# A change to a kernel

A Trainium2 kernel in raw Bass. Each change is traced through the code before it is run; then its result is given, and at the end why.

## The inputs

From the reference program:

~~~python
kernel_name = 'mk_xattn_ffn_d4_seqx_r8_94c0ba'
~~~

The reference program's inputs, by name, type and shape:

~~~text
x: float32 [32, 64, 128]
ctx_1024: float32 [32, 64, 128]
L0_xattn_ln1_g: float32 [128]
L0_xattn_ln1_b: float32 [128]
L0_xattn_ln2_g: float32 [128]
L0_xattn_ln2_b: float32 [128]
L0_xattn_Wq: float32 [128, 1024]
L0_xattn_Wkv: float32 [128, 2048]
L0_xattn_Wo: float32 [1024, 128]
L0_ffn_ln_gamma: float32 [128]
L0_ffn_ln_beta: float32 [128]
L0_ffn_fc1_q: int32 [128, 512]
L0_ffn_fc1_scales: float32 [1, 512]
L0_ffn_fc1_bias: float32 [512]
L0_ffn_fc2_q: int32 [512, 128]
L0_ffn_fc2_scales: float32 [4, 128]
L0_ffn_fc2_bias: float32 [128]
L1_xattn_Wq: float32 [128, 128]
L1_xattn_bq: float32 [128]
L1_xattn_Wk: float32 [128, 128]
L1_xattn_bk: float32 [128]
L1_xattn_Wv: float32 [128, 128]
L1_xattn_bv: float32 [128]
L1_xattn_Wo: float32 [128, 128]
L1_xattn_bo: float32 [128]
L1_ffn_w_r1: float32 [128, 32]
L1_ffn_b_r1: float32 [32]
L1_ffn_w_r2: float32 [32, 8]
L1_ffn_b_r2: float32 [8]
L1_ffn_w_h1: float32 [128, 32]
L1_ffn_b_h1: float32 [32]
L1_ffn_w_h2: float32 [32, 1]
L1_ffn_b_h2: float32 [1]
L1_ffn_expert_w1: float32 [8, 256, 64]
L1_ffn_expert_b1: float32 [8, 64]
L1_ffn_expert_w2: float32 [8, 64, 384]
L1_ffn_expert_b2: float32 [8, 384]
L1_ffn_w_s1: float32 [256, 64]
L1_ffn_b_s1: float32 [64]
L1_ffn_w_s2: float32 [64, 384]
L1_ffn_b_s2: float32 [384]
L1_ffn_shared_weight: float32 []
L1_ffn_w_f1: float32 [128, 256]
L1_ffn_b_f1: float32 [256]
L1_ffn_w_f2: float32 [256, 128]
L1_ffn_b_f2: float32 [128]
L1_ffn_integration_weight: float32 [128]
L1_ffn_mu: float32 [128]
L2_xattn_Wq: float32 [128, 128]
L2_xattn_bq: float32 [128]
L2_xattn_Wk: float32 [128, 128]
L2_xattn_bk: float32 [128]
L2_xattn_Wv: float32 [128, 128]
L2_xattn_bv: float32 [128]
L2_xattn_Wo: float32 [128, 128]
L2_xattn_bo: float32 [128]
L2_ffn_W_in: float32 [128, 512]
L2_ffn_b_in: float32 [512]
L2_ffn_W_out: float32 [512, 128]
L2_ffn_b_out: float32 [128]
L3_xattn_Wq: float32 [128, 128]
L3_xattn_bq: float32 [128]
L3_xattn_Wk: float32 [128, 128]
L3_xattn_bk: float32 [128]
L3_xattn_Wv: float32 [128, 128]
L3_xattn_bv: float32 [128]
L3_xattn_Wo: float32 [128, 128]
L3_xattn_bo: float32 [128]
L3_ffn_gate_w: float32 [8, 128]
L3_ffn_weight: float32 [8, 128, 128]
~~~

## The kernel

This version passes the check below. Parts that the changes do not touch are left out, as marked.

~~~python
from contextlib import ExitStack
import numpy as np
import concourse.bass as bass
from concourse import mybir
F32 = mybir.dt.float32
BF16 = mybir.dt.bfloat16
I32 = mybir.dt.int32
U32 = mybir.dt.uint32
ALU = mybir.AluOpType
ACT = mybir.ActivationFunctionType
AX = mybir.AxisListType
B, S, D = 32, 64, 128
P = 128
TILES = B * S // P
BANKS = 8
# ... lines 16 to 19 left out
DH2 = D // H2
# ... lines 21 to 51 left out
        for fills, job, n, k in jobs:
# ... lines 53 to 57 left out
        self.at, self.banks, self.per_pair = {}, banks or {}, None
    def bank(self, job, t):
        b = self.banks[job]
        return b[t.n] if isinstance(b, dict) else b[t.n % 2]
    def before(self, job, t, more=0):
# ... lines 63 to 68 left out
    at, n = {}, 0
    for name, width in parts:
        at[name] = (n, width)
# ... lines 72 to 94 left out
def build(nc, A, out, stop=99):
    banks = Banks()
    ctx = ExitStack()
    with ctx:
        def sb(name, shape, dt=F32):
            return ctx.enter_context(nc.sbuf_tensor(name, shape, dt))
# ... lines 101 to 107 left out
        cT = sb("cT", [P, B * S])
# ... lines 109 to 120 left out
        def col(table, at, name, i=0, n=1):
# ... lines 122 to 136 left out
        twiceb = sb("twiceb", [P, P], BF16)
        m1b = sb("m1b", [P, P], BF16)
        m23b = sb("m23b", [P, 2, 512], BF16)
# ... lines 140 to 175 left out
        psum = ctx.enter_context(nc.psum_tensor("psum", [P, BANKS, 512], F32))
        def ps(k, n=512, m=0):
            return psum[:, k, m:m + n]
        full = [sem(f"bank_full{k}") for k in range(BANKS)]
        free = [sem(f"bank_free{k}") for k in range(BANKS)]
        def fill(pe, plan, job, t):
            pe.wait_ge(free[plan.bank(job, t)], plan.before(job, t, 1))
# ... lines 183 to 193 left out
        LOADS = [("w0qk0", *half_qk(0)), ("x_tok", x_tok[:, 0:EARLY], A["x_tok"][:, 0:EARLY]), ("ident", const[:, 0:P], A["const"][:, 0:P]),
# ... lines 195 to 197 left out
                 ("w0q", w0q[:, :, :], A["w0q"]), ("cT", cT[:, :], A["cT"]), ("wa", wa[:, :], A["wa"]),
# ... lines 199 to 207 left out
        def sp_load_be2(sp):
# ... lines 209 to 212 left out
            sel = A["const"][0:E, slice(CONST["sel"][0], CONST["sel"][0] + EC * P)].rearrange("e (c h k) -> e c h k", c=EC, h=2)
# ... lines 214 to 221 left out
        def sp_load_w1f(sp):
            def put(name, src, rows=slice(0, P), a=0, width=None):
# ... lines 224 to 235 left out
            low, high = slice(0, HE), slice(HE, P)
# ... lines 237 to 302 left out
        def act_setup_rest(act):
            nc.scalar.activation(dv("tanh"), vec("shared"), ACT.Tanh, scale=0.5).then_inc(sw_tanh, 1)
            for n, scale in enumerate((D ** -0.5, DH2 ** -0.5, DH2 ** -0.5)):
# ... lines 306 to 309 left out
        def dve_setup(dve):
            have(dve, "const")
            nc.vector.tensor_copy(identb[:, :], ident)
            for r in (slice(0, S), slice(S, P)):
                nc.vector.tensor_copy(twiceb[r, :].rearrange("p (b k) -> p b k", b=2), ident[r, r].unsqueeze(1).to_broadcast((S, 2, S)))
            nc.vector.tensor_copy(m1b[:, :], mat(const, CONST, "m1"))
            for n in range(2):
                m = nc.vector.tensor_copy(m23b[:, n, :].rearrange("p (h k) -> p h k", k=S),
# ... lines 318 to 411 left out
        class Tail:
            def __init__(self, plan, bias, double=False, affine=None, ready=None, job="lnt", norm=None):
# ... lines 414 to 496 left out
        FRONT_BANKS = {"h": 5, "qk": 4, "s0a": 0, "s0b": 1, "s1a": 2, "s1b": 3, "s": 5, "v": 7, "fo": 6, "out": 4, "q0": 5, "q1": 6, "q2": 7, "pt": 4,
                       "t0a": 0, "t0b": 1, "key": 5, "lat": 7, "lnt": 6, "u0a": 4, "u0b": 5, "att": 1, "l1": 6, "t1a": 2, "t1b": 3, "q3": 0,
# ... lines 499 to 501 left out
        FRONT_PE = [("h", 8), ("qk", 9), ("score", 4), ("as", 9), ("fo", 8), ("out", 5), ("queries", 3), ("pt", 9), ("turn0", 4), ("key", 3),
                    ("lat", 2), ("lnt", 7), ("u0", 4), ("att", 9), ("l1", 8), ("turn1", 4), ("q3", 3), ("l2", 10), ("u1", 4), ("ou", 9)]
        FRONT_ACT = [("h", 8), ("qk", 9), ("exp0", 4), ("e1", 9), ("exp1", 4), ("pt", 9), ("turn0", 4), ("key", 3), ("lat", 2), ("lnt", 7),
                     ("u0", 4), ("l1", 8), ("turn1", 4), ("l2", 10), ("u1", 4)]
        FRONT_DVE = [("add2", 10), ("max0", 4), ("silu", 8), ("max1", 4), ("as", 9), ("own", 0), ("ctx", 1), ("add1", 8), ("again", 6), ("inv0", 4),
                     ("p", 9), ("add0", 5), ("inv1", 4), ("queries", 3), ("apply", 0), ("apply2", 10), ("turn0", 4), ("apply1", 8), ("ctx apply", 1),
                     ("att", 9), ("apply0", 5), ("again apply", 6), ("turn1", 4), ("q3", 3)]
        FRONT_POOL = [("root2", 10), ("own", 0), ("ctx", 1), ("root1", 8), ("again", 6), ("probs0", 4), ("root0", 5), ("probs1", 4), ("bias0", 6),
# ... lines 510 to 555 left out
        def wgt(n, w):
            return mat(wa, WA, f"a{n}{w}")
# ... lines 558 to 594 left out
        def front_pe(pe, kind, n_tile):
# ... lines 596 to 605 left out
            if kind == "qk":
                k = a0.bank("qk", t)
                if t.n == 0:
                    have(pe, "wa", "cT")
                    pe.wait_ge(consts_ready, 1)
                fill(pe, a0, "qk", t)
                nc.tensor.matmul(ps(k, P, P), wgt(1, "k"), cols(cT, t), start=True, stop=True)
                lnT_of(pe, tail_f0, t)
                nc.tensor.matmul(ps(k, P), wgt(1, "q"), cols(lnT, t), start=True, stop=True).then_inc(full[k], 1)
# ... lines 615 to 628 left out
            if kind == "as":
# ... lines 630 to 632 left out
                stored(pe, a0, "qk", t)
# ... lines 634 to 636 left out
                nc.tensor.matmul(ps(k, P), cols(cT, t), wgt(1, "v"), start=True, stop=True).then_inc(full[k], 1)
# ... lines 638 to 686 left out
            if kind == "lnt":
# ... lines 688 to 709 left out
            if kind == "ou":
# ... lines 711 to 713 left out
                nc.tensor.matmul(ps(k, D), y1[u], wgt(1, "o"), start=True, stop=True).then_inc(full[k], 1)
# ... lines 715 to 725 left out
        def front_act(act, kind, n_tile):
# ... lines 727 to 739 left out
            if kind == "qk":
                u, k = a1_slot(t), a0.bank("qk", t)
                if t.n == 0:
                    act.wait_ge(bqs_ready, 3)
                filled(act, a0, "qk", t)
# ... lines 745 to 777 left out
            if kind == "lnt":
# ... lines 779 to 814 left out
        def largest(dve, t, b):
            filled(dve, a0, f"s{b}a", t)
            filled(dve, a0, f"s{b}b", t)
            nc.vector.tensor_reduce(negmax0[:, b, :], psum[:, 2 * b:2 * b + 2, :].rearrange("p a (g k) -> p (a g) k", g=4),
# ... lines 819 to 824 left out
        def front_dve(dve, kind, n_tile):
# ... lines 826 to 843 left out
            if kind == "own":
# ... lines 845 to 899 left out
        def probs(pool, t, b):
            pool.wait_ge(a0_rsum, t.times(2, b + 1))
            for half in range(2):
                g = slice(4 * half, 4 * half + 4)
                pool.tensor_tensor(p0[:, b, g, :], e0[:, b, g, :], rsum0[:, b, g].unsqueeze(2).to_broadcast((P, 4, P)),
                                   ALU.mult).then_inc(a0_probs, 1)
        def front_pool(pool, kind, n_tile):
# ... lines 907 to 909 left out
            if kind == "own":
# ... lines 911 to 960 left out
        def front_dve_run(dve):
            for step in range(FULL_STEPS):
# ... lines 963 to 965 left out
                if step == FIRST_SCORES:
                    first = ("own", "ctx", "max0", "max1", "inv0", "queries")
# ... lines 968 to 983 left out
        SIDE = {"A": slice(0, HE), "B": slice(HE, P)}
        def turns():
            return [((0, 0), None, 1, None), ((1, 0), (0, 0), None, None), ((0, 1), (1, 0), None, None), ((1, 1), (0, 1), 2, None),
                    ((2, 0), (1, 1), 3, 0), ((3, 0), (2, 0), None, 1), ((2, 1), (3, 0), None, None), ((3, 1), (2, 1), None, None)]
        def pe_turn(new, old, routed, ended):
            def at(kind, arg=None):
                return [(kind, *new, arg)]
            def of(kind):
                return [(kind, *old, None)] if old else []
            first = [] if new[0] or new[1] else [("R", 0, 0, None)]
            order = first + (at("O") if new[1] == 0 and new[0] else []) + at("H", 0) + at("H", 1)
            order += [("L", 0, 0, None)] + at("H", 2) + at("H", 3) + at("H", "s") + [("R", 1, 0, None)] + at("O") if first else []
            if new[1] == 0:
                order += at("M", "A0") + at("M", "B0")
                order += (at("H", 2) if not first else []) + at("M", "A1") + (at("H", 3) if not first else []) + at("M", "B1")
                order += (at("H", "s") if not first else []) + at("M", "A2") + at("M", "B2") + at("M", "AB")
            else:
                order += at("H", 2) + at("H", 3) + at("H", "s")
            order += of("F") + ([("L" if first else "R", routed, 0, None)] if routed else []) + at("B", BETA) + at("X", BETA)
            order += [("L", routed, 0, None)] if routed and not first else []
            order += [("Z", ended, 1, None)] if ended is not None else []
            if new[1] == 0:
                order += of("ha") + of("G") + at("W") + at("B", GATE) + at("X", GATE)
            else:
                order += at("B", GATE) + at("X", GATE) + of("ha") + of("G") + at("B", ALPHA) + at("X", ALPHA)
            return order
        def scaled_by_act(c, it):
            return it != c % 2 and (c, it) != (N1 - 2, 1)
        def act_turn(new, old, routed, ended):
            def at(kind, arg=None):
                return [(kind, *new, arg)]
            def of(kind):
                return [(kind, *old, None)] if old else []
            first = [] if new[0] or new[1] else [("R", 0, 0, None)]
            if new[1] == 0:
                order = first + (at("O") if new[0] else []) + at("H", 0) + at("H", 1) + at("M", "A0") + at("M", "B0") + at("H", 2) + at("M", "A1")
                order += at("H", 3) + at("M", "B1") + at("H", "s") + at("M", "A2") + at("M", "B2") + at("M", "AB")
            else:
                order = at("H", 0) + at("H", 1) + at("H", 2) + at("H", 3) + at("H", "s")
            order += of("F") + ([("R", routed, 0, None)] if routed and not first else []) + at("C", BETA)
            routing = [("K", routed, 0, None)] if routed and not first else []
            if new[1] == 0:
                order += of("ha") + at("D") + at("W") + routing + at("C", GATE)
            else:
                order += at("D") + routing + at("C", GATE) + of("ha") + (of("G") if scaled_by_act(*old) else []) + at("C", ALPHA)
            return order
        def dve_turn(new, old, routed, ended):
            def at(kind, arg=None):
                return [(kind, *new, arg)]
            def of(kind):
                return [(kind, *old, None)] if old else []
            first = [] if new[0] or new[1] else [("L", 0, 0, None), ("K", 0, 0, None)]
            order = first
            for m in MASKS:
                order = order + at("M", m)
            if old and old[1] == 0:
                order += of("V")
            order += [("L", 1, 0, None), ("K", 1, 0, None)] if first else []
            order += at("err") + at("clamp") + ([("L", routed, 0, None)] if routed and not first else [])
            routing = [("K", routed, 0, None)] if routed and not first else []
            if new[1] == 0:
                order += of("G") + ([("Z", ended, 1, None)] if ended is not None else []) + at("S") + routing + at("U") + at("E")
            else:
                order += at("S") + routing + of("G") + at("U") + at("E") + at("P")
            return order
        LAST, PREV = N1 - 1, N1 - 2
        def of_last(kind, arg=None):
            return (kind, LAST, 1, arg)
        def of_prev(kind):
            return (kind, PREV, 1, None)
        PE_END = [of_last("B", BETA), of_last("X", BETA), ("lnt0", 0), ("lnt0", 1), of_last("B", GATE), of_last("X", GATE),
                  ("lnt0", 2), ("lnt0", 3), of_last("B", ALPHA), of_last("X", ALPHA), of_prev("ha"), of_prev("G"), ("qk", 0), ("qk", 1),
                  ("s", 0), ("v", 0), of_last("F"), ("v", 1), of_last("ha"), ("s", 1), ("qk", 2), of_last("G"), ("lnt0", 4), of_prev("Z"),
                  ("t", 0), ("qk", 3), of_last("Z")]
        ACT_END = [of_last("C", BETA), ("lnt0", 0), ("lnt0", 1), of_last("D"), ("lnt0", 2), ("lnt0", 3), of_last("C", GATE),
                   of_last("C", ALPHA), of_prev("ha"), ("qk", 0), ("qk", 1), ("v", 0), of_last("F"), ("v", 1), of_last("ha"), ("exp table", 0),
                   ("qk", 2), ("s", 0), ("lnt0", 4), ("t", 0), ("qk", 3), ("s", 1)]
        DVE_END = [of_last("err"), ("own", 0), ("own", 1), ("apply", 0), ("apply", 1), ("own", 2), ("own", 3), of_last("clamp"), ("apply", 2),
                   ("apply", 3), ("own", 4), of_last("S"), ("apply", 4), of_last("U"), of_last("E"), of_last("P"), ("max", 0), ("s", 0), of_prev("G"),
                   ("max", 1), ("s", 1), ("own", 5), of_prev("Z"), of_last("G"), ("apply", 5), of_last("Z")]
        POOL_END = [("root", 0), ("root", 1), ("own", 0), ("own", 1), ("root", 2), ("root", 3), ("own", 2), ("own", 3), ("root", 4), ("own", 4), ("km", 0), ("km", 1),
                    ("km", 2), ("root", 5), ("own", 5), ("km", 3)]
# ... lines 1066 to 1073 stand in the diff
        DRAIN_PE = [("lnt", 11), ("K", 0), ("av", 14), ("ot", 13), ("v", 15), ("t", 15), ("out", 13), ("lnt", 12), ("ot", 14), ("av", 15), ("out", 14),
                    ("ot", 15), ("out", 15), ("lnt", 13), ("K", 1), ("lnt", 14), ("V", 0), ("lnt", 15)]
        DRAIN_ACT = [("lnt", 11), ("ot", 13), ("v", 15), ("t", 15), ("ot", 14), ("Kh", 0), ("lnt", 12), ("Kh", 1), ("ot", 15), ("Kh", 2), ("lnt", 13),
                     ("Kh", 3), ("lnt", 14), ("Kh", 4), ("lnt", 15)]
        DRAIN_DVE = [("tail", 12), ("rsum", 14), ("av", 14), ("add", 13), ("stats", 13), ("largest", 0), ("rsum", 15), ("av", 15), ("add", 14),
                     ("stats", 14), ("tail", 13), ("add", 15), ("stats", 15), ("tail", 14), ("largest", 1), ("tail", 15), ("largest", 2)]
        DRAIN_BANKS = {("K", 0): 7, ("av", 14): 1, ("ot", 13): 3, ("out", 13): 3, ("lnt", 12): 0, ("ot", 14): 6, ("out", 14): 6, ("av", 15): 2, ("K", 1): 1,
                       ("ot", 15): 3, ("lnt", 13): 0, ("out", 15): 3, ("V", 0): 5, ("lnt", 14): 0, ("lnt", 15): 0}
        def drained(order, drain):
            rest = [x for x in drain if x[0] not in ("K", "V", "Kh", "largest")]
            at = order.index(rest[0])
            assert sorted(order[at:]) == sorted(rest), (order[at:], rest)
            return order[:at] + drain
        def att_steps(order, done=()):
            return [x for step in range(TILES + ATT_LAST) for x in ((kind, step - lag) for kind, lag in order)
                    if 0 <= x[1] < TILES and x not in done]
        def att_plain(order):
            return att_steps([(kind, lag) for kind, lag in order if kind not in ("lnt0", "own", "apply", "root")])
        def att_outputs(kind):
            return {"s": ["s0", "s1", "s2", "s3"], "t": ["t1", "t0"]}.get(kind, [kind])
        def outputs(x):
            kind, c, it, arg = x
            if kind == "H":
                return [f"h{it}{arg}"]
            if kind == "M":
                return [f"m{it}{arg}"]
            if kind == "B":
                return [f"c{it}A{arg}", f"c{it}B{arg}"]
            if kind == "X":
                return [f"c{it}s{p}" for p in shared_parts(it, arg)]
            return {"R": ["rh"], "L": ["lg"], "O": ["oh"], "W": ["cwA", "cwB"], "Z": ["xo"], "F": [f"hh{it}", f"f1{it}0", f"f1{it}1"],
                    "ha": [f"ha{it}"], "G": [f"f2{it}"]}[kind]
        def shared_parts(it, p):
            return {BETA: (BETA, GATE), GATE: (ALPHA,) if it else (), ALPHA: ()}[p]
        def front(kind, n):
            return ("front", kind, n)
        def of_first(kind, arg=None):
            return (kind, 0, 0, arg)
        PE_MIX = [front("qk", 11), front("h", 12), front("as", 11), of_first("R"), front("out", 15), of_first("H", 0), front("lnt", 13),
                  front("fo", 12), of_first("H", 1), front("pt", 11), of_first("L"), of_first("H", 2), front("att", 11), front("h", 13),
                  of_first("H", 3), front("l1", 12), front("ou", 11), of_first("H", "s"), front("l2", 10), front("lnt", 14), ("R", 1, 0, None),
                  front("fo", 13), of_first("O"), front("h", 14), of_first("M", "A0"), of_first("M", "B0"), front("l1", 13),
                  of_first("M", "A1"), of_first("M", "B1"), front("lnt", 15), of_first("M", "A2"), front("l2", 11), of_first("M", "B2"),
                  ("L", 1, 0, None), of_first("M", "AB"), front("fo", 14), front("h", 15), of_first("B", BETA), front("l1", 14),
                  of_first("X", BETA), front("qk", 12), of_first("W"), front("fo", 15), front("as", 12), of_first("B", GATE),
                  of_first("X", GATE), front("l1", 15)]
        ACT_MIX = [front("qk", 11), front("h", 12), front("lnt", 13), front("e1", 11), ("gelu table", 0), of_first("R"), of_first("H", 0),
                   front("pt", 11), of_first("H", 1), of_first("K"), of_first("H", 2), front("h", 13), of_first("H", 3), front("l1", 12),
                   front("l2", 10), front("lnt", 14), of_first("H", "s"), of_first("O"), ("R", 1, 0, None), front("h", 14), of_first("M", "A0"), of_first("M", "B0"), front("l1", 13),
                   of_first("M", "A1"), of_first("M", "B1"), front("lnt", 15), of_first("M", "A2"), front("l2", 11), of_first("M", "B2"),
                   of_first("M", "AB"), front("h", 15), ("K", 1, 0, None), front("l1", 14), of_first("C", BETA), front("qk", 12),
                   of_first("D", 12), of_first("W"), of_first("C", GATE), front("l1", 15)]
        DVE_MIX = [front("add2", 10), front("as", 11), front("silu", 12), front("add0", 15), front("apply2", 10), front("p", 11),
                   front("add1", 12), front("again", 14), front("apply0", 15), front("apply1", 12), of_first("L"), front("again apply", 14),
                   front("att", 11), of_first("K"), front("silu", 13), front("again", 15), front("add2", 11), front("add1", 13),
                   front("again apply", 15), front("apply1", 13), front("apply2", 11), of_first("M", "A0"), front("silu", 14), of_first("M", "B0"),
                   of_first("M", "A1"), of_first("M", "B1"), of_first("M", "A2"), front("add1", 14), of_first("M", "B2"),
                   of_first("M", "AB"), ("L", 1, 0, None), front("apply1", 14), of_first("err"), front("silu", 15), ("K", 1, 0, None),
                   of_first("clamp"), front("as", 12), front("add1", 15), of_first("S"), front("apply1", 15), of_first("U"), front("p", 12),
                   of_first("E")]
        POOL_MIX = [("clear", 0), ("root2", 10), ("bias0", 14), ("root0", 15), ("root1", 12), ("again", 14), ("bias1", 12), ("again", 15),
                    ("root1", 13), ("bias0", 15), ("root2", 11), ("bias1", 13), ("root1", 14), ("bias1", 14), ("root1", 15), ("bias1", 15),
                    ("root2", 12), ("root2", 13), ("root2", 14), ("root2", 15)]
        LATE_TILES = {(1, 0): 13, (0, 1): 14, (1, 1): 15, (2, 0): 16}
        def put(order, new, at):
            out = []
            for x in order:
                out += [x]
                out += [front(kind, n) for after, kind, n in at if (x[:3] == (after[0], *new) and x[3] == after[1]) or after == x]
            return out
        def with_late(order, new, engine):
            n = LATE_TILES.get(new)
            if n is None:
                return order
            old = n - 1
            of_old = next((x[1:3] for x in order if x[0] == "F"), (0, 0))
            at = {"pe": [(("H", 1), "pt", old), (("H", 2) if new[1] else ("M", "B0"), "att", old), (("H", "s") if new[1] else ("M", "AB"), "ou", old), (("B", BETA), "l2", old),
                         (("X", BETA), "qk", n), (("G", *of_old, None) if new[1] == 0 else ("B", GATE), "as", n)],
                  "act": [(("H", 1), "pt", old), (("F", *of_old, None), "l2", old), (("C", BETA), "qk", n)],
                  "dve": [(("M", "B0" if new[1] else "A0"), "att", old), (("M", "A2"), "add2", old), (("M", "AB"), "apply2", old), (("clamp", None), "as", n),
# ... lines 1154 to 1171 left out
        a2_pe, a2_act, a2_dve, a2_pool = (att_steps(order, done) for order, done in (
            (ATT_PE, pe_order), (ATT_ACT, act_order), (ATT_DVE, dve_order), (ATT_POOL, POOL_END)))
# ... lines 1174 to 1220 left out
        def w1(name, a=0, b=None, rows_=slice(0, P)):
# ... lines 1222 to 1234 left out
        def f1_pe(pe, x):
# ... lines 1236 to 1247 left out
            if kind == "L":
                k = start("lg")
                stored(pe, f1, "rh", t)
                for i in range(TC):
                    m = nc.tensor.matmul(ps(k, E, E * i), f1_rb[:, n, i * P:(i + 1) * P], w1("r2", rows_=slice(0, 32)), start=True, stop=True)
                m.then_inc(full[k], 1)
            if kind == "O":
                k = start("oh")
                pe.wait_ge(f1_onehot[n], nth(c, 1, 1))
                bank = psum[0:96, k, :].bitcast(BF16)
# ... lines 1258 to 1322 left out
        def f1_act(act, x):
# ... lines 1324 to 1328 left out
            if kind == "R":
                k = take("rh")
                nc.scalar.activation(f1_rb[:, n, :], psum[0:32, k, :], ACT.Gelu, bias=vec("b_r1")[0:32, :]).then_inc(free[k], 1)
# ... lines 1332 to 1334 left out
            if kind == "O":
                k = take("oh")
                nc.scalar.activation(f1_ohT[:, n, :], psum[0:96, k, :].bitcast(BF16)[:, 0:C1], ACT.Copy).then_inc(free[k], 1)
# ... lines 1338 to 1373 left out
            if kind == "F":
                k, r = take(f"hh{it}"), SIDE["B"]
                nc.scalar.activation(f1_bb[r, n, 0, :], psum[r, k, :], ACT.Gelu, bias=col(v1f, VECS, "b_h1")[r, :]).then_inc(free[k], 1)
# ... lines 1377 to 1387 left out
        def f1_dve(dve, x, chain):
# ... lines 1389 to 1478 left out
            if kind == "P":
                for i, parts in ((slice(0, 1), "s"), (slice(1, 3), "AB")):
# ... lines 1481 to 1551 left out
        pool_parts.append(f1_pool_run)
        pe_parts.append(f1_pe_run)
        act_parts.append(f1_act_run)
        dve_parts.append(f1_dve_run)
        def f1_over(eng):
            for c in range(N1 - 2, N1):
                stored(eng, f1, "xo", At(c))
        def sp_load_later(sp):
            f1_over(sp)
            for name, dst, src in LATER:
                sp.dma_start(dst, src).then_inc(loaded[name], 16)
        sp_parts.append(sp_load_later)
        HALF = H2 // 2
        QUAD = H2 // 4
        used["n"] = ARENA - (2 * 2 * HALF * 18 + HALF + QUAD)
        Vx = carve(2 * 2 * HALF * 18).rearrange("p (u g c) -> p u g c", u=2, c=18)
        head8 = carve(HALF)
        head4 = carve(QUAD)
        a_cleared, a_half, a_built = sem("a_cleared"), sem("a_half"), sem("a_built")
        v3 = w0[:, NW3F + 8:NW3F + 8 + B * S]
        km3 = [x.rearrange("p (i b h k) -> p i b h k", i=TC, b=2, h=QUAD) for x in (
            sclA[:, :, :].rearrange("p h d -> p (h d)"), prjB[:, :, :].rearrange("p h d -> p (h d)"), ctx_tok[:, :], w1f[:, 0:B * S])]
        bk3 = sb("bk3", [P, QUAD])
        v3_built = sem("v3_built")
        ahead = {}
        last_tiles = {}
        def form_keys(pe, plan, job, at, c):
            k = plan.bank(job, at)
            fill(pe, plan, job, at)
            nc.tensor.matmul(ps(k), wgt(3, "k"), cT[:, c * C1:(c + 1) * C1], start=True, stop=True).then_inc(full[k], 1)
        def form_values(pe, plan, job, at, c):
            k = plan.bank(job, at)
            fill(pe, plan, job, at)
            for i in range(TC):
                for b in range(2):
                    for r in range(2):
                        w = wgt(3, "v").rearrange("p (g q c) -> p g q c", q=2, c=DH2)[:, :, r, :]
                        x = cT[:, c * C1 + i * P + b * S:c * C1 + i * P + (b + 1) * S]
                        m = nc.tensor.matmul(psum[r * S:(r + 1) * S, k, i * P + b * S:i * P + (b + 1) * S], x, w, start=True, stop=True)
            m.then_inc(full[k], 1)
        def keep_keys(act, c, pieces=range(4)):
            plan, job, at = ahead["K", c]
            k = plan.bank(job, at)
            filled(act, plan, job, at)
            if c == 0:
                act.wait_ge(a_half, 3)
            for h in pieces:
                m = nc.scalar.activation(km3[c][:, :, :, h, :], ps(k).rearrange("p (i b k) -> p i b k", i=TC, b=2), ACT.Identity,
                                         bias=bk3[:, h:h + 1], scale=head4[:, h:h + 1])
                if h == QUAD - 1:
                    m.then_inc(free[k], 1)
        def keep_values(act, c):
            plan, job, at = ahead["V", c]
            k = plan.bank(job, at)
            filled(act, plan, job, at)
            nc.scalar.activation(v3[:, c * C1:(c + 1) * C1], ps(k), ACT.Copy).then_inc(free[k], 1)
        def kept(eng, what, t):
            stored(eng, *ahead[what, t.n // TC])
        def attention(n, before, bias, own=None):
            late = own is not None
            a = f1 if late else a3
            if late:
                before = Tail(a, own, job="lnt0", norm=normF)
            tail = Tail(a, bias, norm=normA if late else normE)
            used["n"] = 10 * C1 if late else 21 * C1
            km = carve(2 * 2 * QUAD * S).rearrange("p (u b h k) -> p u b h k", u=2, b=2, h=QUAD)
            qT2 = carve(2 * P).rearrange("p (u q) -> p u q", u=2)
            e2 = carve(2 * H2 * S).rearrange("p (u h k) -> p u h k", u=2, h=H2)
            pT2 = carve(2 * HALF * P).rearrange("p (u g q) -> p u g q", u=2, g=HALF)
            o2 = carve(2 * D).rearrange("p (u d) -> p u d", u=2)
            oT2 = carve(P)
            rs2 = carve(2 * H2).rearrange("p (u h) -> p u h", u=2)
            max2 = carve(2 * H2).rearrange("p (u h) -> p u h", u=2)
            kT2 = carve(2 * P).rearrange("p (u k) -> p u k", u=2) if late else None
            assert used["n"] <= (24 * C1 if late else ARENA - (2 * 2 * HALF * 18 + HALF + QUAD)), used
            spread, maxed, exped, inverted = (sem(f"a{n}_{x}") for x in ("spread", "max", "exp", "rsum"))
            def on_pe(pe, kind, n_tile):
                t = At(n_tile)
                if (kind, n, n_tile) in ATT_CLOCK:
                    fill(pe, a, kind, t)
# ... lines 1632 to 1641 stand in the diff
                    else:
                        pe.wait_ge(spread, t.times(1, 1))
                    keys = km3[t.n // TC][:, t.n % TC, :, :, :] if n == 3 else km[:, u, :, :, :]
                    for i in range(4):
                        r, k = slice(i * 32, (i + 1) * 32), a.bank(f"s{i}", t)
                        for b in range(2):
                            m = nc.tensor.matmul(psum[b * S:(b + 1) * S, k, 0:QUAD * S], qT2[r, u, b * S:(b + 1) * S],
                                                 keys[r, b, :, :].rearrange("p h k -> p (h k)"), start=False, stop=True)
                        m.then_inc(full[k], 1)
                if kind == "K":
                    form_keys(pe, a, "K", t, t.n)
                if kind == "V":
                    form_values(pe, a, "V", t, t.n)
                if kind == "lnt":
                    tail.turn(pe, t)
                if kind == "v":
# ... lines 1658 to 1667 stand in the diff
                    fill(pe, a, "ot", t)
                    stored(pe, a, "av", t)
                    nc.tensor.transpose(ps(k, P), o2[:, t.n % 2, :], ident).then_inc(full[k], 1)
                if kind == "t":
                    pe.wait_ge(exped, t.times(1, 1))
                    for i in (1, 0):
                        k = a.bank(f"t{i}", t)
                        fill(pe, a, f"t{i}", t)
                        for j in range(4):
                            h = i * HALF + 2 * j
                            m = nc.tensor.transpose(ps(k, P, j * P), e2[:, t.n % 2, h:h + 2, :].rearrange("p h k -> p (h k)"), ident)
                        m.then_inc(full[k], 1)
                if kind == "out":
                    k = a.bank("out", t)
                    fill(pe, a, "out", t)
                    stored(pe, a, "ot", t)
                    nc.tensor.matmul(ps(k, D), oT2, wgt(n, "o"), start=True, stop=True).then_inc(full[k], 1)
                if kind == "av":
                    u, k = t.n % 2, a.bank("av", t)
                    fill(pe, a, "av", t)
                    if n == 3:
                        pe.wait_ge(v3_built, t.n + 1)
                    else:
                        stored(pe, a, "v", t)
                    for i in range(2):
                        stored(pe, a, f"t{i}", t)
                    for g in range(HALF):
                        for b in range(2):
                            for q in (slice(b * S, b * S + 32), slice(b * S + 32, (b + 1) * S)):
                                m = nc.tensor.matmul(psum[q, k, g * 18:(g + 1) * 18], pT2[:, u, g, q], Vx[:, u, b * HALF + g, :],
                                                     start=True, stop=True)
                    m.then_inc(full[k], 1)
                if kind == "qk":
                    k = a.bank("qk", t)
                    if t.n == 0:
                        have(pe, "cT")
                    fill(pe, a, "qk", t)
                    if n == 2:
                        nc.tensor.matmul(ps(k, P, P), wgt(n, "k"), cols(cT, t), start=True, stop=True)
                    lnT_of(pe, before, t)
                    nc.tensor.matmul(ps(k, P), wgt(n, "q"), cols(lnT, t), start=True, stop=True).then_inc(full[k], 1)
                if kind == "lnt0":
                    before.turn(pe, t)
            def on_act(act, kind, n_tile):
                t = At(n_tile)
                if kind == "exp table":
                    act.preload_act_table(ACT.Exp)
                if kind == "lnt":
                    tail.store(act, t)
                if kind == "Kh":
                    keep_keys(act, t.n // QUAD, [t.n % QUAD])
                if kind == "v":
                    u = t.n % 2
                    if n == 3:
                        kept(act, "V", t)
                        x, done = cols(v3, t), v3_built
                    else:
                        filled(act, a, "v", t)
                        x, done = ps(a.bank("v", t), D), free[a.bank("v", t)]
                    if t.n == 0 and n == 2:
                        act.wait_ge(a_built, 2)
                    if t.n >= 2:
                        filled(act, a, "av", t - 2)
                    for r in range(2):
                        rows_ = slice(r * S, (r + 1) * S)
                        m = nc.scalar.activation(Vx[rows_, u, :, r * 9:r * 9 + DH2], x[rows_, :].rearrange("p (g c) -> p g c", c=DH2), ACT.Copy)
                    m.then_inc(done, 1)
                if kind == "ot":
                    k = a.bank("ot", t)
                    filled(act, a, "ot", t)
                    nc.scalar.activation(oT2, ps(k, P), ACT.Copy).then_inc(free[k], 1)
                if kind == "t":
                    u = t.n % 2
                    for i in (1, 0):
                        k = a.bank(f"t{i}", t)
                        filled(act, a, f"t{i}", t)
                        nc.scalar.activation(pT2[:, u, 4 * i:4 * i + 4, :], ps(k), ACT.Copy).then_inc(free[k], 1)
                if kind == "qk":
                    u, k = t.n % 2, a.bank("qk", t)
                    filled(act, a, "qk", t)
# ... lines 1748 to 1751 left out
                    nc.scalar.activation(qT2[:, u, :], ps(k, P), ACT.Identity, bias=bqs[:, n - 1:n], scale=DH2 ** -0.5).then_inc(free[k], 1)
                if kind == "lnt0":
# ... lines 1754 to 1758 left out
            def on_dve(dve, kind, n_tile):
                t = At(n_tile)
                if kind == "own":
# ... lines 1762 to 1764 left out
                if kind == "max":
# ... lines 1766 to 1768 left out
                    s = psum[:, 0:4, 0:QUAD * S].rearrange("p a (h k) -> p a h k", k=S)
# ... lines 1770 to 1774 left out
                if kind == "s":
# ... lines 1776 to 1779 left out
                    nc.vector.tensor_tensor(e2[:, u, :, :].rearrange("p (a h) k -> p a h k", h=QUAD), psum[:, 0:4, 0:QUAD * S].rearrange("p a (h k) -> p a h k", k=S),
                                            max2[:, u, :].rearrange("p (a h) -> p a h", h=QUAD).unsqueeze(3).to_broadcast((P, 4, QUAD, S)), ALU.subtract) \
# ... lines 1782 to 1785 left out
                if kind == "rsum":
                    filled(dve, a, "av", t)
                    o = ps(a.bank("av", t), H2 * 9).rearrange("p (h c) -> p h c", c=9)
                    nc.vector.reciprocal(rs2[:, t.n % 2, :], o[:, :, DH2]).then_inc(inverted, 1)
# ... lines 1790 to 1795 left out
                if kind == "av":
                    u, k = t.n % 2, a.bank("av", t)
                    if t.n >= 2:
                        filled(dve, a, "ot", t - 2)
                    dve.wait_ge(inverted, t.times(1, 1))
                    o = ps(k, H2 * 9).rearrange("p (h c) -> p h c", c=9)
                    nc.vector.tensor_tensor(o2[:, u, :].rearrange("p (h c) -> p h c", c=DH2), o[:, :, 0:DH2],
                                            rs2[:, u, :].unsqueeze(2).to_broadcast((P, H2, DH2)), ALU.mult).then_inc(free[k], 1)
                if kind == "apply":
                    before.apply(dve, t)
            def on_pool(pool, kind, n_tile):
# ... lines 1807 to 1809 left out
                if kind == "km":
                    u = t.n % 2
                    stored(pool, a, "qk", t)
# ... lines 1813 to 1816 left out
                    pool.tensor_tensor(km[:, u, :, :, :], kT2[:, u, :].rearrange("p (b k) -> p b k", b=2).unsqueeze(2).to_broadcast((P, 2, QUAD, S)),
                                       head4.unsqueeze(1).unsqueeze(3).to_broadcast((P, 2, QUAD, S)), ALU.mult).then_inc(spread, 1)
# ... lines 1819 to 1822 left out
                if kind == "own":
# ... lines 1824 to 1828 left out
            def dve_build(dve):
# ... lines 1830 to 1833 left out
                nc.vector.tensor_tensor(head4, head8[:, 0:QUAD], head8[:, QUAD:HALF], ALU.add).then_inc(a_half, 1)
                dve.wait_ge(a_half, 2)
                nc.vector.tensor_scalar(bk3[:, :], head4, vec("a3_bk"), None, ALU.mult).then_inc(a_half, 1)
                nc.vector.tensor_copy(Vx.rearrange("p u g (r c) -> p (u g) r c", c=9)[:, :, :, DH2],
# ... lines 1838 to 1854 left out
        ATT_CLOCK = {('av', 2, 15): 2, ('ot', 2, 15): 2, ('out', 2, 15): 1, ('lnt', 3, 14): 5, ('ot', 3, 15): 2}
        tail_a2 = attention(2, None, [mat(rows, ROWS, "f2_bo")], own=[crow[:, 0, :]])
# ... lines 1857 to 1879 left out
        LATE_BANKS = {"s0": 0, "s1": 1, "s2": 2, "s3": 3, "ot": 4, "t1": 7, "t0": 6, "qk": 6, "out": 4, "f2 out": 5, "f2 turn": 7, "lnt": 7, "av": 4, "p0": 7, "p1": 6, "f3 gate": 5}
        LATE_JOBS = {"f2 out": "out", "f2 turn": "lnt", "f3 gate": "gate"}
# ... lines 1882 to 1884 left out
        LATE_PE = [("f3 gate", 0), ("s", 5), ("qk", 4), ("ot", 7), ("t", 6), ("out", 7), ("f3 p", 0), ("f2 out", 2), ("f2 turn", 3), ("av", 6),
                   ("lnt", 8)]
        LATE_ACT = [("qk", 4), ("ot", 7), ("t", 6), ("v", 5), ("f3 p", 0), ("f2 round", 0), ("f2 store", 3), ("s", 5), ("f3 tanh", 0), ("lnt", 8)]
        LATE_DVE = [("f3 top", 0), ("max", 5), ("f2 apply", 3), ("tail", 8), ("add", 7), ("s", 5), ("stats a", 7), ("f3 p", 0), ("f2 add", 2),
                    ("rsum", 6), ("stats b", 7), ("f2 stats a", 2), ("av", 6), ("f2 stats b", 2), ("f2 whole", 0), ("f3 weights", 0)]
# ... lines 1890 to 1945 left out
        def f2_largest(dve, i):
            stored(dve, tail_a2.plan, "lnt", At(PARTS2[i + 1] - 1))
            m = nc.vector.tensor_reduce(sm("x_parts", i, 1), lnT[:, PARTS2[i] * P:PARTS2[i + 1] * P], AX.X, ALU.max, apply_absolute_value=True)
            f2_link(dve, m)
        def f2_dve_first(dve):
            def link(m):
                f2_link(dve, m)
            def top(name, plan, job, done):
                k = plan.bank(job, T0)
                filled(dve, plan, job, T0)
                nc.vector.tensor_reduce(sm(name)[0:1, :], psum[0:1, k, 0:P], AX.X, ALU.max).then_inc(done, 1)
# ... lines 1957 to 1994 left out
        def largest_row(pe, name, plan, job, own):
            k = plan.bank(job, T0)
            fill(pe, plan, job, T0)
            pe.wait_ge(own, 1)
            nc.tensor.transpose(psum[0:1, k, 0:P], sm(name), ident).then_inc(full[k], 1)
# ... lines 2000 to 2135 left out
        def f3_act(act, kind, n):
            if kind == "f3 tanh":
                act.wait_ge(f3_gap, n + 1)
                nc.scalar.activation(tanh3[:, slice(*G3[n])], gap3[:, slice(*G3[n])], ACT.Tanh, scale=0.5).then_inc(f3_tanh, 1)
# ... lines 2140 to 2156 left out
        def f3_dve(dve, kind, n, count):
# ... lines 2158 to 2161 left out
            if kind == "f3 top":
                a, b = G3[n]
                r, n_ = slice(a, b), b - a
# ... lines 2165 to 2182 left out
            if kind == "f3 weights":
                r, n_ = slice(*G3[n]), G3[n][1] - G3[n][0]
# ... lines 2185 to 2317 left out
def _constants():
# ... lines 2319 to 2327 left out
    return _columns(CONST, NCONST, {
        "ident": np.eye(P), "two": (p[:, None] % S == np.arange(S)[None, :]), "head": (p[:, None] // DH2 == np.arange(H2)[None, :]),
# ... lines 2330 to 2334 left out
def kernel(**i):
# ... lines 2336 to 2352 left out
    arrays = {
        "x_tok": _tokens(i["x"]), "ctx_tok": _tokens(i["ctx_1024"]),
        "cT": i["ctx_1024"].reshape(B * S, D).T,
# ... lines 2356 to 2382 left out
~~~

## The check

Each version is built for the chip and then run in the instruction-level simulator with its race detector on. The run must end, and the outputs must be finite and agree with the reference within bounds. A version can fail by a data race, a semaphore race, a deadlock, NaN or inf, wrong values, a read of memory that it has not written, or a refusal by the build. The simulator fills memory that was never written with NaN and refuses most reads of bytes that still belong to an earlier tile.

## Change 1, to the kernel above

~~~diff
--- before.py
+++ after.py
@@ -1066,8 +1066,8 @@
         END_BANKS = {("ha1", PREV): 7, ("f21", PREV): 4, ("hh1", LAST): 5, ("f110", LAST): 6, ("f111", LAST): 7, ("ha1", LAST): 5,
                      ("f21", LAST): 6, ("xo", PREV): 4, ("xo", LAST): 4}
         ATT_BANKS = {"s0": 0, "s1": 1, "s2": 2, "s3": 3, "lnt": 4, "v": 6, "ot": 7, "t1": 5, "t0": 4, "out": 7, "av": 6, "qk": 7, "lnt0": 5}
-        ATT_PE = [("s", 4), ("lnt", 9), ("v", 5), ("ot", 7), ("t", 5), ("out", 7), ("av", 6), ("qk", 2), ("lnt0", 1)]
-        ATT_ACT = [("lnt", 9), ("v", 5), ("ot", 7), ("t", 5), ("qk", 2), ("lnt0", 1), ("s", 4)]
+        ATT_PE = [("s", 4), ("lnt", 9), ("ot", 7), ("t", 5), ("out", 7), ("v", 5), ("av", 6), ("qk", 2), ("lnt0", 1)]
+        ATT_ACT = [("lnt", 9), ("ot", 7), ("t", 5), ("v", 5), ("qk", 2), ("lnt0", 1), ("s", 4)]
         ATT_DVE = [("own", 0), ("max", 4), ("tail", 8), ("add", 7), ("s", 4), ("rsum", 6), ("stats", 7), ("av", 6), ("apply", 0)]
         ATT_POOL = [("root", 0), ("km", 2), ("tail", 7), ("bias", 8), ("own", 1)]
         ATT_LAST = 9
@@ -1632,10 +1632,14 @@
                     keep_clock(pe, a.bank(kind, t), ATT_CLOCK[kind, n, n_tile])
                 if kind == "s":
                     u = t.n % 2
-                    for i in (0, 2, 1, 3):
-                        r = slice(i // 2 * S, (i // 2 + 1) * S)
-                        fill(pe, a, f"s{i}", t)
-                        nc.tensor.matmul(ps(a.bank(f"s{i}", t), QUAD * S), twiceb[r, :], m23b[r, n - 2, 0:QUAD * S], start=True, stop=False)
+                    for own in range(2):
+                        for i in ((1, 0, 3, 2) if own else range(4)):
+                            r, job = slice(i * 32, (i + 1) * 32), f"s{i ^ own}"
+                            if not own:
+                                fill(pe, a, job, t)
+                            for b in range(2):
+                                nc.tensor.matmul(psum[b * S:(b + 1) * S, a.bank(job, t), 0:QUAD * S], twiceb[r, b * S:(b + 1) * S],
+                                                 m23b[r, n - 2, 0:QUAD * S], start=not own, stop=False)
                     stored(pe, a, "qk", t)
                     if n == 3:
                         kept(pe, "K", t)
@@ -1658,10 +1662,10 @@
                     k = a.bank("v", t)
                     fill(pe, a, "v", t)
                     for b in range(2):
-                        for r in range(2):
-                            w = wgt(n, "v").rearrange("p (g q c) -> p g q c", q=2, c=DH2)[:, :, r, :]
-                            m = nc.tensor.matmul(psum[r * S:(r + 1) * S, k, b * S:(b + 1) * S], cT[:, t.n * P + b * S:t.n * P + (b + 1) * S],
-                                                 w, start=True, stop=True)
+                        for i in range(4):
+                            w = wgt(n, "v").rearrange("p (g q c) -> p g q c", q=2, c=DH2)[:, :, i // 2, :]
+                            x = t.n * P + b * S + i % 2 * 32
+                            m = nc.tensor.matmul(psum[i * 32:(i + 1) * 32, k, b * S:(b + 1) * S], cT[:, x:x + 32], w, start=True, stop=True)
                     m.then_inc(full[k], 1)
                 if kind == "ot":
                     k = a.bank("ot", t)
~~~

### Trace

1. The hunks, in order.
   a. `ATT_PE`: `("v", 5)` moves from before `("ot", 7)` to after `("out", 7)`. `ATT_ACT`: `("v", 5)` moves to after `("t", 5)`. Touched: issue order of banks 4 to 7, `Vx`, `pT2`, `oT2`.
   b. Kind "s": four mask matmuls with 64 rows and 128 output columns become sixteen with 32 rows and 64 columns. They read `twiceb` and `m23b` and write the banks of s0 to s3, two contributions per bank.
   c. Kind "v": four matmuls of 64 output partitions become eight of 32. They read `cT` and `wa` and write bank 6.

2. Do the hand-written lists still match hunk a? `drained` takes `order.index(rest[0])`, where `rest[0]` is ("lnt", 11), and asserts that the tail is the same set. With lag 9, lnt 11 falls in step 20. In `ATT_PE` only "s" stands before it, and 20 − 4 = 16 is not a tile; in `ATT_ACT` nothing does. The PE tail from there holds ot 13, t 15, out 13, v 15, av 14 and then steps 21 to 24. `v 15` stays behind `lnt 11`, so the set equals `DRAIN_PE` without K and V. On ACT the tail is lnt 11, ot 13, t 15, v 15 and later entries, again the set in `DRAIN_ACT`. The assertion holds. `PE_END` already holds v 0 and v 1, so v 2 in step 7 is the first moved one.

3. Bank order. Bank 6 carries "v" and "av": step k issues v(k−5) then av(k−6), both before and after. Bank 7 carries ot, out, qk; bank 5 t1 and lnt0; bank 4 lnt and t0. None of these relative orders changes, so the printed assignments give the same fill sequence. The body of the plan class is left out.

4. Can the new order make a cycle? Take step 10.
   - PE: s6, lnt1, ot3, t5, out3, v5, av4, qk8, lnt0 9.
   - ACT: lnt1, ot3, t5, v5, qk8, lnt0 9, s6.
   - PE t5 waits for `exped` of tile 5, which ACT "s" gave in step 9. PE out3 waits for ACT ot3, which precedes ACT t5.
   - PE v5 needs bank 6 freed from av3, by DVE "av" in step 9. ACT v5 waits for av3, issued by PE in step 9. PE av4 needs bank 6 freed by ACT v5, and ACT v5 stands behind ACT t5, whose transposes PE issued before v5.
   - The last steps are replaced by the drain lists, which are unchanged.
   No wait points forward in a loop.

5. Does ACT "t" lose a guard on `pT2`? It has only `filled(act, a, f"t{i}", t)` and writes `pT2[:, u, ...]`, read by av of tile t−2. Formerly ACT "v" stood in front with `filled(act, a, "av", t - 2)`. Now, in step 10, ACT t5 writes slot 1 while av3 was its reader. ACT ot3 stands before t5 in ACT's strict FIFO. It waits for PE ot3, which carries `stored(pe, a, "av", t)` for tile 3; that release comes from DVE "av", which waits on `inverted`, whose producer waits for `filled(dve, a, "av", t)`. So av3's completion reaches ACT t5 through semaphores. The lag of ot is 7 and that of t is 5, so this covers tile t−2 on every step. At step 7, ot0 precedes t2; at step 6, t1 has no earlier reader in its slot. In `DRAIN_ACT`, ot 13 still precedes t 15. The guard is replaced, not lost.

6. `oT2` has one slot. ACT ot3 writes it after PE out2 read it. Bank 7 gives the chain: out2, its consumer's release, qk7, its release by ACT, then the fill of ot3. ACT "v" was never that chain's link. `Vx` keeps its own wait inside "v". That place is safe.

7. Hunk b, by hand. H2 is 16 (DH2 = 8 from `rearrange(... c=DH2)` with nine columns per head and bank widths), so QUAD is 4 and the width is 256 fp32, half a bank.
   - own=0: i=0 rows 0–31 to s0, i=1 rows 32–63 to s1, i=2 rows 64–95 to s2, i=3 rows 96–127 to s3.
   - own=1: i=1 gives `1 ^ 1` = s0, i=0 gives s1, i=3 gives s2, i=2 gives s3.
   So s0 and s1 get rows 0–63 and s2 and s3 rows 64–127, the halves that `i // 2 * S` gave. `twiceb` holds a 64-square identity twice per half, so rows 0–31 place mask rows q = 0–31 and write zeros for q = 32–63; rows 32–63 add the rest. The sum is the old mask exactly.

8. Are the accumulate bits right? With own=0, `start=True` for b=0 writes partitions 0–63 and clears quadrants 0 and 1 of the bank; b=1 clears quadrants 2 and 3. The Trainium skill's PSUM page makes the cleared region the bank by the quadrants written, so the two do not clear each other. own=1 has start=False and adds where bits are set; the scores use `start=False, stop=True` over the same 64-partition blocks. `fill` runs for all four jobs in own=0, before any own=1 write. Correct.

9. Do different row tiles collide in one bank? The PSUM page warns that two row tiles must not write one bank × quadrant at once. Row tile 0 writes s0, later row tile 1 writes s0.
   - Row tile 1's s0 write must follow row tile 1's own s1 write on the same sub-arrays. That s1 write started after row tile 0's s0 write and streams the same 256 columns; the TensorE page states that matmuls start and end in program order. So the s0 write of tile 0 is over.
   - Row tile 0's s1 write starts after row tile 1's s0 write has started, hence after the old s1 write ended. The pair 2 and 3 repeats this.
   - Score i=0 on row tile 0 waits for that tile's s1 write, which came after the s0 write of tile 1. Score 1 into s1 follows score 0, hence after tile 0's s1 write.
   The order `(1, 0, 3, 2)` keeps them apart. How strictly the detector models row tiles is not shown; this remains a risk.

10. Operand legality: bf16 on both sides, start partitions 0, 32, 64, 96 equal for both, output at 0 or 64 with 64 columns. That is the shape the score matmuls already have in `qT2[r, u, b * S:(b + 1) * S]`, with r of 32 rows. Both buffers have the same writers as before.

11. Hunk c. i=0,1 use r=0 and tokens 0–31, 32–63, into partitions 0–63; i=2,3 use r=1 into 64–127. This equals the old layout `r * S + token`. The largest index is 1920 + 64 + 32 + 32 = 2048, the width of `cT`. Each output starts at a quadrant with 32 rows, and all eight use the full 128 rows, so they are column tiles of one row tile, which may share a bank. The b=1 start clears bits only, so b=0's data stays. `m` is the last matmul, and completion is in order, so its increment covers all eight.

12. No fault was found. The riskiest new accesses are the second mask write by another row tile, closed by the i ^ own order with in-order TensorE, and ACT "t" writing `pT2` ahead of "v", closed by `stored(pe, a, "av", t)` through ACT "ot". The forecast is that the version passes, with a bank conflict as the main remaining doubt.

Verdict before the run: it passes the check (chance of passing: 85 in 100).

### Result

The version failed with a data race.

~~~text
PsumBankConflict: PSUM bank conflict (core 0): PE WRITE(psum) and the earlier PE WRITE(psum) both use PSUM bank 0, partitions 0-31, and nothing orders them: the earlier instruction is PE instruction #1951 and engine PE is only synchronized with PE instructions through #1948. PSUM collision: two Tensor Engine matmuls from different row tiles (stationary operands at SBUF partitions 0 and 32, tiling mode 32x64) write the same PSUM bank quadrant (partitions 0-63 and 0-63) without ordering. The PE array runs different row tiles of one tiling mode concurrently; on trn2 this is NRT error 1004 (PSUM_COLLISION) at 4 or more fp32 columns per matmul and silently wrong sums at 1-2 columns.
Prior Instruction I-3448 :  PE Matmult wait:S[bank_free0]>=80 out=[dt.float32@psum_set:[[4096, 64], [1, 256]]] in=[dt.bfloat16@m23b_set:[[1024, 32], [1, 256]], dt.bfloat16@twiceb_set:[[128, 32], [1, 64]]] start_tensor_calc=True stop_tensor_calc=False tile_size=(32, 64) tile_position=(0, 0) 
Current Instruction I-3459 :  PE Matmult out=[dt.float32@psum_set:[[4096, 64], [1, 256]]] in=[dt.bfloat16@m23b_set+32768:[[1024, 32], [1, 256]], dt.bfloat16@twiceb_set+4096:[[128, 32], [1, 64]]] start_tensor_calc=False stop_tensor_calc=False tile_size=(32, 64) tile_position=(32, 0) 
~~~

## Trying a fix

The message names two PE writes to bank 0, partitions 0-31, both in mode 32x64: prior #1951 (I-3448), `start=True`, at `tile_position=(0, 0)`, and current I-3459 at `(32, 0)`. PE is synchronized only through #1948. For s0, `own=0` with `i=0` reads rows 0-31. Then `own=1` with `i=1` gives `1 ^ 1`, s0 again, from rows 32-63. The `job = f"s{i ^ own}"` line sets this off. Step 9 relies on issue order instead of a completion wait between row tiles. Score `i` repeats the slip: it writes s`i` after row tile `i ^ 1`, and no wait there covers a mask write. The repair here waits for completion at both changes. One PE counter serves both attentions, replacing `a3_spread`: the printed `spread` wait is for n=2 only.

~~~diff
--- before.py
+++ after.py
@@ -1573,5 +1573,5 @@
             sclA[:, :, :].rearrange("p h d -> p (h d)"), prjB[:, :, :].rearrange("p h d -> p (h d)"), ctx_tok[:, :], w1f[:, 0:B * S])]
         bk3 = sb("bk3", [P, QUAD])
-        v3_built = sem("v3_built")
+        v3_built, a_masked = sem("v3_built"), sem("a_masked")
         ahead = {}
         last_tiles = {}
@@ -1625,5 +1625,6 @@
             kT2 = carve(2 * P).rearrange("p (u k) -> p u k", u=2) if late else None
             assert used["n"] <= (24 * C1 if late else ARENA - (2 * 2 * HALF * 18 + HALF + QUAD)), used
-            spread, maxed, exped, inverted = (sem(f"a{n}_{x}") for x in ("spread", "max", "exp", "rsum"))
+            spread = sem(f"a{n}_spread") if late else None
+            maxed, exped, inverted = (sem(f"a{n}_{x}") for x in ("max", "exp", "rsum"))
             def on_pe(pe, kind, n_tile):
                 t = At(n_tile)
@@ -1632,6 +1633,8 @@
                     keep_clock(pe, a.bank(kind, t), ATT_CLOCK[kind, n, n_tile])
                 if kind == "s":
-                    u = t.n % 2
+                    u, passes = t.n % 2, 2 * (TILES * (n - 2) + t.n)
                     for own in range(2):
+                        if own:
+                            pe.wait_ge(a_masked, passes + 1)
                         for i in ((1, 0, 3, 2) if own else range(4)):
                             r, job = slice(i * 32, (i + 1) * 32), f"s{i ^ own}"
@@ -1639,6 +1642,8 @@
                                 fill(pe, a, job, t)
                             for b in range(2):
-                                nc.tensor.matmul(psum[b * S:(b + 1) * S, a.bank(job, t), 0:QUAD * S], twiceb[r, b * S:(b + 1) * S],
-                                                 m23b[r, n - 2, 0:QUAD * S], start=not own, stop=False)
+                                m = nc.tensor.matmul(psum[b * S:(b + 1) * S, a.bank(job, t), 0:QUAD * S], twiceb[r, b * S:(b + 1) * S],
+                                                     m23b[r, n - 2, 0:QUAD * S], start=not own, stop=False)
+                        m.then_inc(a_masked, 1)
+                    pe.wait_ge(a_masked, passes + 2)
                     stored(pe, a, "qk", t)
                     if n == 3:
~~~

Each pass ends with an increment on its last matmul; PE matmuls complete in order, so each wait covers every mask write before another row tile uses its bank. The counter belongs to PE alone, with 32 increments per attention, so no cycle should arise. The semaphore total stays the same: `a_masked` takes the place of `a3_spread`. Left-out lines could still use `spread` for n=3, or hunk c could hide another collision; a pass remains likely. Chance of passing: 83 in 100.

The patched version passed the check.

The pass confirms that completion waits order the two passes, and the patch cures the reported race while keeping all sixteen small matmuls; the patched version was not run on a chip. It gives up overlap between passes, since each `wait_ge` waits for all eight mask writes of a pass. The passing run holds the second wait, the reordered lists and the "v" hunk, but no run tested any of them alone. The single counter also needs PE to issue every "s" of attention 2 before the first of attention 3, which rests on left-out lines; the pass bears this out, since a smaller count would leave the waits of attention 3 unmet.

## Why change 1 failed

The deciding rule stands in the message and on the PSUM page of the Trainium skill: different row tiles of one tiling mode may not write one bank × quadrant at the same time, and software must synchronize them. Queue order is not accepted as that. Before the change each bank took its mask from a single 64-row tile, and the scores, in another tiling mode, used only row tile i for s{i}.

On a chip the outcome is unclear. The PSUM page measured such collisions, as error 1004 at four or more columns, and here there are 256. The TensorE page says matmuls start and complete in program order, and several matmuls separate these two. Whether this spacing keeps them apart is not run.

The trace in hindsight. Step 9 went wrong. It found the right pair and the right rule, then closed it with "So the s0 write of tile 0 is over", resting on in-order completion through row tile 1's own s1 write. That shows only that the earlier write ends before the s1 write ends. The TensorE page says a drain overlaps the next fill, so a start after s1 streaming is not a start after s1 completion. The printed loops contain no wait of PE on a mask matmul: `fill` runs only for `own=0` and waits for the bank to be freed earlier. Those lines sufficed to forecast this race.

Step 9's claims about the s1 write, the pair 2 and 3 and the scores fail by the same rule; the patched version puts a wait before the scores too, but no run tested the scores without it.

Step 12 repeats the false closing when it calls the second mask write "closed by the i ^ own order with in-order TensorE". Step 10 holds for the shape of the operands; it says nothing of ordering, and the score matmuls it compares with put only one 32-row tile into each bank. Steps 2 to 6 and 11 cover changes that the patched version keeps.

To carry over. When matmuls from different row tiles of one tiling mode write the same PSUM bank and quadrant, accumulating or not, check that a semaphore wait, direct or through another engine, or an explicit drain orders the later write after the earlier one completes, or let only one row tile write there; TensorE queue order does not count as that wait.
